# A change to a kernel

A Trainium2 kernel in raw Bass. Each change is traced through the code before it is run; then its result is given, and at the end why.

## The inputs

From the reference program:

~~~python
kernel_name = 'mk_conv_seq_d2_conv_nhwc64_r4_99efa2'
~~~

The reference program's inputs, by name, type and shape:

~~~text
x: float32 [4, 64, 64, 16]
L0_conv_g1: float32 [16]
L0_conv_b1: float32 [16]
L0_conv_g2: float32 [16]
L0_conv_b2: float32 [16]
L0_conv_w_te: float32 [16, 32]
L0_conv_b_te: float32 [32]
L0_conv_w_fc: float32 [64, 64]
L0_conv_b_fc: float32 [64]
L0_conv_w_tp: float32 [32, 16]
L0_conv_b_tp: float32 [16]
L0_conv_w_fe: float32 [16, 32]
L0_conv_b_fe: float32 [32]
L0_conv_w_dw: float32 [3, 3, 1, 32]
L0_conv_b_dw: float32 [32]
L0_conv_w_fp: float32 [32, 16]
L0_conv_b_fp: float32 [16]
L1_conv_w_hidden: float32 [16, 192]
L1_conv_w_qkv: float32 [3, 3, 192, 192]
L1_conv_w_out: float32 [64, 16]
L1_conv_ln1_scale: float32 [16]
L1_conv_ln1_bias: float32 [16]
L1_conv_ln2_scale: float32 [64]
L1_conv_ln2_bias: float32 [64]
~~~

## The kernel

This version passes the check below. Parts that the changes do not touch are left out, as marked.

~~~python
from contextlib import ExitStack
import numpy as np
import concourse.bass as bass
from concourse import mybir
F32, BF16 = mybir.dt.float32, mybir.dt.bfloat16
ACT = mybir.ActivationFunctionType
ALU = mybir.AluOpType
AX = mybir.AxisListType
P = 128
NB, S, C = 4, 64, 16
G2 = NB // 2
H0 = 32
U = S // 2 + 1
S2 = S + 2
HID = 192
# ... lines 16 to 23 left out
UV = U * S
EPS0, EPS1 = 1e-3, 1e-6
NX = 4
NW = S // NX
WJ = NX + 2
KW = WJ * C + WJ
WARM = 7
FPN = 96
def columns(*sizes):
    at, place = 0, {}
    for name, n in sizes:
        place[name] = (at, at + n)
        at += n
    return place, at
FIRST, NFIRST = columns(("f1c", 2 * U), ("f1s", 2 * U), ("mask", 2 * NB), ("sign", 1))
MORE, NMORE = columns(("dre", S), ("dim", S), ("selre", S), ("selim", S), ("nselim", S), ("ev", 2 * S), ("e2", P), ("ident", P),
# ... lines 40 to 45 stand in the diff
                    ("bfe", H0), ("dw", 3 * NX * H0), ("wfp", FPN), ("wo", 2 * C), ("b_tp", C), ("b_fp", C), ("hid", 2 * H0))
def constants():
    first, more, taps = np.zeros((P, NFIRST)), np.zeros((P, NMORE)), np.zeros((C, NTAPC))
    def put(name, a):
        for place, k in ((FIRST, first), (MORE, more), (TAPC, taps)):
            if name in place:
                lo, hi = place[name]
                k[:a.shape[0], lo:hi] = a.reshape(a.shape[0], hi - lo)
    n = np.arange(S)
    th = 2 * np.pi * np.outer(n, np.arange(U)) / S
    eye2 = np.eye(2)
    put("f1c", np.einsum("ab,yu->aybu", eye2, np.cos(th)).reshape(P, 2 * U))
    put("f1s", np.einsum("ab,yu->aybu", eye2, -np.sin(th)).reshape(P, 2 * U))
# ... lines 59 to 62 left out
    mask = np.zeros((2, NB, C, 2, NB))
    for b in range(NB):
# ... lines 65 to 67 left out
    put("mask", mask.reshape(P, 2 * NB))
    sign = np.ones((P, 1))
    sign[3 * H0:] = -1
    put("sign", sign)
    sel = np.zeros((2, NB, 2, C, NB, C))
    for r in range(2):
        for b in range(NB):
# ... lines 75 to 80 left out
    w[:U] = 2
    w[0] = w[U - 1] = 1
# ... lines 83 to 100 left out
    fr, fi, ir, ii = map(by_pixel, (fr, fi, ir, ii))
# ... lines 102 to 105 left out
    put("rep", np.concatenate([np.tile(np.eye(C), (1, WJ)), np.zeros((C, WJ))], 1))
# ... lines 107 to 136 left out
    for dy in range(3):
# ... lines 138 to 149 left out
def two_blocks(nc, x, weights, wqkv, first, more, taps, ones_rows, norm2, out):
    with ExitStack() as ctx:
        def sb(name, shape, dtype=F32):
            return ctx.enter_context(nc.sbuf_tensor(name, shape, dtype))
        def sem(name):
            return ctx.enter_context(nc.semaphore(name))
        psum = ctx.enter_context(nc.psum_tensor("psum", [P, 8 * 512], F32))
        bank = [psum[:, 512 * i:512 * i + 512] for i in range(8)]
        padded = nc.dram_tensor("padded", (SLOTS, C, NB, 8 * S2), F32, kind="Internal").ap()
        parts = nc.dram_tensor("parts", (NB, 8, 3, C, 8 * S2), BF16, kind="Internal").ap()
        kf, km, kt, wt = sb("kf", [P, NFIRST]), sb("km", [P, NMORE]), sb("kt", [C, NTAPC]), sb("wt", [P, NWTS])
        def const(name, rows=P):
            for place, k in ((FIRST, kf), (MORE, km), (TAPC, kt), (WTS, wt)):
                if name in place:
                    lo, hi = place[name]
                    return k[0:min(rows, k.shape[0]), lo:hi]
        def vec(name, rows=P):
            n = WTS["vecs"][0] + VECS.index(name)
            return wt[0:rows, n:n + 1]
        xt = sb("xt", [P, G2, S, C])
        x1 = sb("x1", [P, G2, S, C])
        x2 = sb("x2", [P, G2, S, C])
        xc = sb("xc", [P, G2, S, C])
        sq = sb("sq", [P, G2, S, C])
        zp = sb("zp", [P, G2, S2, C])
        st = sb("st", [P, G2, 4, S])
        spec = sb("spec", [P, 2 * UV])
        f1 = spec[:, 0:UV].rearrange("p (u b c) -> p u b c", u=U, b=NB)
        hc = spec[:, UV:2 * UV]
        tr = sb("tr", [P, G2, 2, 10, S2])
        UW = S * S2
        arena = sb("arena", [P, 4 * UW])
        sp = arena[:, 0:UV]
        gl = arena[:, 2176:2176 + 4096].rearrange("p (i b n) -> p i b n", i=2, b=NB)
        ht = arena[:, 6272:6272 + 4096].rearrange("p (u n) -> p u n", u=S)
        yy = arena[:, 10368:10368 + 2048].rearrange("p (j q x) -> p j q x", j=4, q=8)
        uw = arena[:, 0:NW * NB * S2].rearrange("p (t b y) -> p t b y", t=NW, b=NB)
        gd = arena[:, 4224:4224 + NW * NB * S].rearrange("p (t b y) -> p t b y", t=NW, b=NB)
# ... lines 188 to 190 left out
        smix = sb("smix", [P, 2 * NB])
        wmix1 = sb("wmix1", [P, NB, 2, 2 * H0])
        hb = sb("hb", [H0, 2])
        wmix2 = sb("wmix2", [P, 2 * C])
        feg = sb("feg", [C, H0])
        brep = sb("brep", [C, KW])
        wdw = sb("wdw", [KW, 3, NX, H0])
# ... lines 198 to 215 left out
        oc = flat(zp)[:, 0:3 * 512].rearrange("p (i n) -> p i n", i=3)
        oq = flat(zp)[:, 3 * 512:4 * 512]
        qkv = [a.rearrange("p (e t n) -> p e t n", e=2, t=4) for a in
               (spec[:, 0:8 * HID], spec[:, 8 * HID:16 * HID], flat(sq)[:, 0:8 * HID], flat(x1)[:, 0:8 * HID])]
        fin = flat(sq)[:, 8 * HID:8 * HID + 512].rearrange("p (i n) -> p i n", i=2)
        ot = xt
        weighted_v = [[spec[:, 8 * HID * q + 512 * r:8 * HID * q + 512 * r + 512] for r in range(2)] for q in range(2)]
# ... lines 223 to 230 stand in the diff
        fe_ready, mix_ready, wdw_ready, wo_ready = map(sem, "fe_ready mix_ready wdw_ready wo_ready".split())
# ... lines 232 to 238 stand in the diff
        dw_mm, gelu2, fp_mm, x2_done = sem("dw_mm"), sem("gelu2"), sem("fp_mm"), sem("x2_done")
        tr_mm, tr_ev = sem("tr_mm"), sem("tr_ev")
        st_dma = [sem(f"st_dma{b}") for b in range(NB)]
        st9_dma = [sem(f"st9_dma{b}") for b in range(NB)]
        part_act, part_dve = sem("part_act"), sem("part_dve")
        im_ld = [[sem(f"im_ld{b2}{th}") for th in range(2)] for b2 in range(2)]
        tiled, qkv_mm, qkv_ev = sem("tiled"), sem("qkv_mm"), sem("qkv_ev")
        f_mm, k_ev, prod, o_mm = sem("f_mm"), sem("k_ev"), sem("prod"), sem("o_mm")
        o_summed, o_centred, o_squared, o_var, o_sd, o_norm, gated = map(sem, "o_summed o_centred o_squared o_var o_sd o_norm gated".split())
        yt_mm, yt_ev, pj_mm, pj_ev, out_add, out_st = map(sem, "yt_mm yt_ev pj_mm pj_ev out_add out_st".split())
        ld_n2, tiled9 = sem("ld_n2"), sem("tiled9")
        gv_ready, bv_ready, weighted = sem("gv_ready"), sem("bv_ready"), sem("weighted")
        block = ctx.enter_context(nc.Block())
        def spans(n):
            return slice(512 * n, min(512 * n + 512, UV))
        def planes(g):
            return sq[:, g].rearrange("p x c -> p (x c)").rearrange("p (c x) -> p c x", c=C)
        def f1_bank(j):
            return bank[(0, 1, 2, 3, 4, 0, 1, 2)[j]]
        def f1_evac(copy, j):
            g, c4 = divmod(j, 4)
# ... lines 260 to 266 stand in the diff
            return copy(uw[0:WJ * C, 4 * t4:4 * t4 + 4, 2 * g:2 * g + 2, 1:S + 1], src)
        def xs(h):
            return slice(S // 2 * h, S // 2 * (h + 1))
        def half_no(k, g, h):
            return 2 * (G2 * k + g) + h + 1
        def parts_ready(b):
            return b + 3 + 2 * (b // 2)
# ... lines 274 to 277 left out
        def tr_bank(g, i):
            return bank[(0, 6)[g] + i]
        def x1_bank(j):
            return bank[4 + j]
        def where(n):
            j, r = divmod(n, 4)
            w, b2 = divmod(j, 2)
# ... lines 285 to 289 left out
        def gather_into(copy, dst, src, e, n):
            g, th, b2, p, yh = where(n)
            for h in range(2):
                a = src[:, 1 - b2, :, 4 * th + 2 * p + h, 4 * e * yh:4 * e * yh + 4 * e].rearrange("p x (t y) -> p t x y", t=4)
                o = copy(dst[:, n % 2, 2 * h:2 * h + 2].rearrange("p a (q x y) -> p (a q) x y", q=2, x=8), a)
            return o
        def unit_cols(u):
            w, p = divmod(u, 2)
            x0 = 32 * (w % 2) + 16 * p
            return w // 2, slice(x0, x0 + 16)
# ... lines 300 to 303 left out
        def o_bank(i):
            return bank[4 + i % 2]
        def f_banks(m):
            return (bank[2], bank[3]) if m < 31 else (bank[0], bank[1])
# ... lines 308 to 310 left out
        def yt_bank(i):
            return bank[6 if i < 15 else 0]
        def unit_bank(u):
            return bank[7 if u < 7 else 1]
        def fin_of(u):
            return fin if u < 7 else fin_last
        def gd_of(j):
            g, t4 = divmod(j, 4)
            return gd[:, 4 * t4:4 * t4 + 4, 2 * g:2 * g + 2, :]
# ... lines 320 to 327 stand in the diff
            sp_.wait_ge(wfold_ready, 1)
            for t in range(FULL):
                j, e = divmod(t, 2)
                dx, dy = divmod(t, 3)
                row = GROUPS[dy][0] + C * dx
                sp_.dma_start(wc[row:row + C, :], wfold[32 * j:32 * j + C, HID * e:HID * e + HID]).then_inc(wc_ld, 16)
            sp_.wait_ge(w9_split, 1)
            for r, (_, part) in enumerate(SPLIT):
                sp_.dma_start(wc9[C * r:C * r + C, :], w9s[:, part, :]).then_inc(wc_ld, 16)
            sp_.wait_ge(m2_mm, 5)
            sp_.dma_start(uw[WJ * C:KW, :, :, :].rearrange("p t b y -> p (t b y)"), ones_rows).then_inc(ld_ones, 16)
            def store_padded(b):
                g, b2 = divmod(b, 2)
                sp_.wait_ge(tr_ev, 2 * (g + 1))
                for s0, s1, lane, t0 in ((1, 9, 0, 1), (0, 1, 7, 0), (9, 10, 0, 2)):
                    sp_.dma_start(padded[s0:s1, :, b, :].rearrange("s c n -> (s c) n"),
                                  tr[C * lane:C * (lane + s1 - s0), g, b2, t0:t0 + 8, :].rearrange("p t y -> p (t y)")).then_inc(st_dma[b], 16)
            def store_parts(b):
                sp_.wait_ge(part_dve, parts_ready(b))
                for s0, s1, lane, t0 in LANES[0:1 if b == 0 else 2]:
                    for i in range(3):
                        sp_.dma_start(parts[b, s0 - 2:s1 - 2, i], tr9[C * lane:C * (lane + s1 - s0), b % 2, i, t0:t0 + 8, :]
                                      .rearrange("p t y -> p (t y)")).then_inc(st9_dma[b], 16)
            def load_taps(b, th, done):
                t0, t1 = 4 * th, 4 * th + 4
                at, w = S2 * t0, S2 * (t1 - t0) - 2
                sp_.wait_ge(st_dma[b], 16 * PAD_STORES)
                slots = padded.rearrange("s c b n -> (s c) b n")
                for dy, (row, n) in enumerate(GROUPS):
                    dst = ui[row:row + n, 1 - b % 2].rearrange("p x t y -> p x (t y)")[:, :, at:at + w]
                    src = bass.AP(padded.tensor, slots[0:1, b, dy + at:dy + at + w].offset, [[NB * 8 * S2, n], [C * NB * 8 * S2, 8], [1, w]])
                    sp_.dma_start(dst, src).then_inc(done, 16)
            def load_last(b, th, done):
                t0, t1 = 4 * th, 4 * th + 4
                at, w = S2 * t0, S2 * (t1 - t0) - 2
                sp_.wait_ge(st9_dma[b], 16 * PART_STORES)
                rows = parts[b].rearrange("s i c n -> (i c) s n")
                for row, n in GROUPS:
                    dst = ui9[row:row + n, 1 - b % 2].rearrange("p x t y -> p x (t y)")
                    sp_.dma_start(dst[:, :, at:at + w], rows[0:n, :, 2 + at:2 + at + w]).then_inc(done, 16)
# ... lines 368 to 375 left out
            sp_.wait_ge(fp_mm, 8)
# ... lines 377 to 382 left out
            for th in range(2):
                for b2 in range(2):
                    sp_.wait_ge(tiled, 8 * th + 4 * b2 + 4)
                    sp_.wait_ge(tiled9, 8 * th + 4 * b2 + 4)
                    load_chunk(1, th, b2)
            ov = out.rearrange("(g b) y x c -> g (b y) x c", g=G2)
            for u in range(8):
                g, cols = unit_cols(u)
                sp_.wait_ge(out_add, u + 1)
                sp_.dma_start(ov[g, :, cols, :], ot[:, g, cols, :]).then_inc(out_st, 16)
            sp_.wait_ge(out_st, 16 * 8)
        @block.gpsimd
        def _(pool):
            pool.memset(eps[:, 0:1], EPS0).then_inc(ready0, 1)
            pool.memset(eps[:, 1:2], EPS1).then_inc(ready0, 1)
            pool.memset(ht[:, U:U + 8, :], 0.0).then_inc(ready0, 1)
            pool.memset(zp[:, :, 0:S2:S2 - 1, :], 0.0).then_inc(zp_zero, 1)
            pool.wait_ge(ld_first, 16)
            pool.wait_ge(ld_w, 16)
            pool.tensor_scalar(smix[:, :], const("mask"), vec("g1"), None, ALU.mult).then_inc(smix_done, 1)
            pool.memset(tr[:, :, :, :, :], 0.0).then_inc(tr_zero, 1)
            pool.memset(tr9[:, :, :, :, :], 0.0).then_inc(zero9, 1)
            def per_channel(name):
                return const(name).rearrange("p (a c) -> p a c", a=1).broadcast_to([P, S // 2, C])
# ... lines 407 to 411 left out
            def split(left, a, part, signal):
                pool_link(pool.tensor_copy(part[0], a))
                pool_link(pool.tensor_tensor(left, a, part[0], ALU.subtract))
                pool_link(pool.tensor_copy(part[1], left))
                pool.tensor_tensor(part[2], left, part[1], ALU.subtract).then_inc(signal, 1)
            pool.wait_ge(w9_ready, 1)
            split(w9[:, 1, :], w9[:, 0, :], [w9s[:, i, :] for i in range(3)], w9_split)
            for g in range(G2):
                for h in range(2):
                    pool.wait_ge(centred, half_no(0, g, h))
                    pool.tensor_tensor(xt[:, g, xs(h)], xt[:, g, xs(h)], per_channel("b_tp"), ALU.add).then_inc(xb_done, 1)
            pool.wait_ge(m2_mm, 5)
            pool.memset(uw[0:WJ * C, :, :, 0:S2:S2 - 1], 0.0).then_inc(uw_zero, 1)
            for g in range(G2):
                for h in range(2):
                    pool.wait_ge(centred, half_no(1, g, h))
                    pool.tensor_tensor(x1[:, g, xs(h)], x1[:, g, xs(h)], per_channel("b_fp"), ALU.add).then_inc(x1b_done, 1)
            def along(i):
                return ln2[:, i:i + 1, :].broadcast_to([P, 8, CH])
            pool.wait_ge(ld_n2, 16)
            def gate(i):
                y = oc[:, i % 3].rearrange("p (t c) -> p t c", t=8)
                pool.wait_ge(o_norm, i + 1)
                pool_link(pool.tensor_tensor(y, y, along(0), ALU.mult))
                pool_link(pool.tensor_tensor(y, y, along(1), ALU.add))
                pool.tensor_tensor(y, y, v_of(i), ALU.mult).then_inc(gated, 1)
            def weigh(i):
                pool.wait_ge(qkv_ev, 2 * i + 2)
                pool.wait_ge(gated, i - 1)
                for r, ready in enumerate((gv_ready, bv_ready)):
                    pool.tensor_tensor(weighted_v[i - 14][r].rearrange("p (t c) -> p t c", t=8), v_of(i), along(r), ALU.mult).then_inc(ready, 1)
            for i in range(13):
                gate(i)
            weigh(14)
            gate(13)
            weigh(15)
# ... lines 448 to 454 stand in the diff
                act.activation(eps[:, 2 + len(tables):3 + len(tables)], eps[:, 0:1], func)
                tables.append(func)
            def square(k, g, halves=(0, 1)):
                for h in halves:
                    act.wait_ge(centred, half_no(k, g, h))
                    act.activation(sq[:, g, xs(h)], xc[:, g, xs(h)], ACT.Square).then_inc(squared, 1)
            def deviation(k, g, halves=(0, 1)):
                for h in halves:
                    act.wait_ge(var_sum, half_no(k, g, h))
                    act.activation(st[:, g, 2, xs(h)], st[:, g, 1, xs(h)], ACT.Sqrt, bias=eps[:, k // 2:k // 2 + 1],
# ... lines 465 to 477 left out
            square(0, 0)
            deviation(0, 0)
            square(0, 1)
            deviation(0, 1)
            for j in (1, 3):
                act.wait_ge(f1_mm, j + 1)
                f1_evac(act.copy, j).then_inc(f1_act, 1)
            act.wait_ge(ld_w, 16)
            act.wait_ge(ld_taps, 16)
            act.activation(feg[:, :], const("fe", C), ACT.Copy, scale=vec("g2", C)).then_inc(fe_ready, 1)
            act.activation(brep[:, :], const("onessel", C), ACT.Copy, scale=vec("b2", C)).then_inc(fe_ready, 1)
            act.wait_ge(ld_first, 16)
            act.activation(wmix2[:, :], const("tp"), ACT.Copy, scale=const("sign")).then_inc(mix_ready, 1)
            act.wait_ge(smix_done, 1)
            act.wait_ge(te_mm, 1)
            for b in range(NB):
                for s in range(2):
                    act.activation(wmix1[:, b, s, :], bank[7][:, 0:2 * H0], ACT.Copy,
                                   scale=smix[:, NB * s + b:NB * s + b + 1]).then_inc(mix_ready, 1)
            act.activation(hb[:, 0:1], bank[7][0:H0, 64:65], ACT.Identity, bias=vec("b_te", H0)).then_inc(act_chain, 1)
            act.wait_ge(act_chain, 1)
            act.activation(hb[:, 1:2], hb[:, 0:1], ACT.Copy, scale=float(S * S)).then_inc(mix_ready, 1)
            for j in (5, 7):
                act.wait_ge(f1_mm, j + 1)
                f1_evac(act.copy, j).then_inc(f1_act, 1)
            act.wait_ge(wc_mm, 1)
            act.copy(w9[:, 0, :], bank[5][0:C, 0:HID]).then_inc(w9_ready, 1)
            act.copy(wfold[:, :], bank[6][:, 0:2 * HID]).then_inc(wfold_ready, 1)
            load_table(ACT.Gelu)
            for n in range(5):
                w = spans(n).stop - spans(n).start
                for turn, b in enumerate(QUADS):
                    act.wait_ge(m1_mm, NB * n + turn + 1)
                    if n >= 2:
                        act.wait_ge(m2_mm, n - 1)
# ... lines 513 to 521 stand in the diff
                for j in (2 * h, 2 * h + 1):
                    act.wait_ge(w_mm, j + 1)
                    w_evac(act.copy, j).then_inc(w_act, 1)
                square(1, 1, (h,))
            deviation(1, 1)
            for g in range(G2):
                load_table(ACT.Gelu)
                for j in range(4 * g, 4 * g + 4):
# ... lines 530 to 541 left out
                    act.activation(gd_of(j), bank[4 + j % 4][:, :].rearrange("p (t b y) -> p t b y", t=4, b=2),
                                   ACT.Gelu, bias=vec("b_dw")).then_inc(gelu2, 1)
                load_table(ACT.Sqrt)
                square(2, g, (0,))
# ... lines 546 to 549 left out
                square(2, g, (1,))
# ... lines 551 to 616 left out
        @block.vector
        def _(dve):
            done = [0]
            def link(ins_):
                ins_.then_inc(chain, 1)
                done[0] += 1
                dve.wait_ge(chain, done[0])
            def bc(a):
# ... lines 625 to 638 stand in the diff
            def split(g, i, images=(0, 1)):
                dve.wait_ge(tr_mm, 2 * g + 2)
                for b2 in images:
                    dve.wait_ge(part_act, 4 * g + 2 * i + b2 + 1)
                    if i == 0:
                        dve.tensor_tensor(left_of(g, b2), tr[:, g, b2, 1:9, 1:S + 1], part_of(0, b2), ALU.subtract).then_inc(part_dve, 1)
                    else:
                        dve.tensor_tensor(part_of(2, b2), left_of(g, b2), part_of(1, b2), ALU.subtract).then_inc(part_dve, 1)
            def bordered(g):
                for i in range(2):
# ... lines 649 to 656 stand in the diff
            centre(1, 0, xt)
            normalise(0, 0, planes(0).rearrange("p c x -> p x c"))
            centre(1, 1, xt)
            variance(0, 1)
            normalise(0, 1, planes(1).rearrange("p c x -> p x c"))
            for j in range(0, 8, 2):
                dve.wait_ge(f1_mm, j + 1)
# ... lines 664 to 699 stand in the diff
                    t4 = j % 4
                    tx = lambda a: a[:, g, 16 * t4:16 * t4 + 16, :].rearrange("p (t x) c -> p t (x c)", t=4)
                    if t4 == 0:
                        dve.wait_ge(x1b_done, 2 * g + 1)
                    if t4 == 2:
                        dve.wait_ge(x1b_done, 2 * g + 2)
                    dve.wait_ge(fp_mm, j + 1)
                    dve.tensor_tensor(tx(x2), bank[j][:, 0:4 * FPN].rearrange("p (t n) -> p t n", t=4)[:, :, 0:NX * C],
                                      tx(x1), ALU.add).then_inc(x2_done, 1)
                    if j % 2 == 1:
                        dve.wait_ge(x2_done, j + 1)
                        centre(g, t4 // 2, x2)
                variance(2, g)
                if g == 0:
                    normalise(2, 0, xc[:, 0])
# ... lines 715 to 718 left out
                    split(0, 0)
                    split(0, 1, (0,))
                    dve.wait_ge(w_mm, 8)
                    w_evac(dve.tensor_copy, 7).then_inc(w_dve, 1)
                    split(0, 1, (1,))
# ... lines 724 to 730 left out
            def per_group(a):
                return a.rearrange("p (t a) -> p t a", a=1).broadcast_to([P, 8, CH])
            def product(m):
# ... lines 734 to 736 left out
                dve.tensor_tensor(pr[:, m % 2], f_half(m, 0), kh[:, m % 2], ALU.mult).then_inc(prod, 1)
            def o_sum(i):
                dve.wait_ge(o_mm, 2 * i + 2)
                dve.tensor_reduce(out=stat[:, i % 2, 0, :], in_=groups(o_bank(i)), axis=AX.X, op=ALU.add).then_inc(o_summed, 1)
            def o_centre(i):
# ... lines 742 to 744 left out
                dve.scalar_tensor_tensor(out=groups(oc[:, i % 3]), in0=per_group(stat[:, i % 2, 0, :]), scalar=-1.0 / CH, in1=groups(o_bank(i)),
                                         op0=ALU.mult, op1=ALU.add).then_inc(o_centred, 1)
            def o_variance(i):
                dve.wait_ge(o_squared, i + 1)
                dve.tensor_reduce(out=stat[:, i % 2, 1, :], in_=groups(oq if i < 15 else oq_last), axis=AX.X, op=ALU.add).then_inc(o_var, 1)
            def o_scale(i, signal):
                y, s = groups(oc[:, i % 3]), stat[:, i % 2]
                dve.wait_ge(o_sd, i + 1)
                link(dve.reciprocal(s[:, 3, :], s[:, 2, :]))
                dve.tensor_tensor(y, y, per_group(s[:, 3, :]), ALU.mult).then_inc(signal, 1)
            def o_weigh(i):
                y = oc[:, i % 3]
                dve.wait_ge(gv_ready, i - 13)
                link(dve.tensor_tensor(y, y, weighted_v[i - 14][0], ALU.mult))
            def finish(u):
                g, cols = unit_cols(u)
                res = lambda a: a[:, g, cols, :].rearrange("p (h x) c -> p x h c", h=2)
                dve.wait_ge(pj_ev, u + 1)
                link(dve.transpose(fin_of(u)[:, 1], fin_of(u)[:, 0]))
                dve.tensor_tensor(res(ot), fin_of(u)[:, 1].rearrange("p (x h c) -> p x h c", x=8, h=2), res(x2), ALU.add).then_inc(out_add, 1)
            gather(0)
            for n in range(32):
                if n == 7:
                    for i in range(2):
                        split(1, i)
                if n + 1 < 32:
                    gather(n + 1)
                if n == 0:
                    normalise(2, 1, xc[:, 1])
# ... lines 774 to 802 left out
        def _(pe):
            mm = pe.matmul
            def keep_warm(times, a, free=6, cols=512):
                for _ in range(times):
                    mm(bank[free][:, 0:cols], a[:, 0:P], a[:, 0:cols], start=True, stop=True)
            pe.wait_ge(ready0, 3)
            keep_warm(WARM, ht[:, U:U + 8, :].rearrange("p u n -> p (u n)"))
            pe.wait_ge(ld_w, 16)
            fc = const("fc", H0).rearrange("h (r n) -> h r n", r=2)
            for r in range(2):
                mm(bank[7][64 * r:64 * r + 64, 0:2 * H0], const("teT", H0), fc[:, r, :], start=True, stop=True)
            mm(bank[7][0:H0, 64:65], const("te", C), vec("b1", C), start=True, stop=True).then_inc(te_mm, 1)
# ... lines 815 to 823 stand in the diff
                for j in range(4):
                    for q in range(2):
                        mm(bank[6][32 * j:32 * j + 32, 0:2 * HID], hid[:, q, :], wq[:, q, 2 * j:2 * j + 2, :].rearrange("p t n -> p (t n)"),
                           start=(q == 0), stop=(q == 1))
# ... lines 828 to 833 stand in the diff
                if j == 4:
                    conv_weights()
                if j == 5:
                    pe.wait_ge(f1_dve, 1)
                if j == 6:
                    pe.wait_ge(f1_act, 1)
                if j == 7:
                    pe.wait_ge(f1_dve, 2)
                pe.wait_ge(z_done, half_no(0, g, 1))
                for c in range(4):
                    for r, name in enumerate(("f1c", "f1s")):
# ... lines 845 to 866 stand in the diff
                w = spans(n).stop - spans(n).start
                pe.wait_ge(gelu1, NB * n + NB)
                if n >= 1:
                    pe.wait_ge(m2_ev, n)
# ... lines 871 to 901 stand in the diff
                if n >= 2:
                    ht_step(n - 2)
# ... lines 904 to 910 stand in the diff
                for j in range(2 * g, 2 * g + 2):
                    for c in range(8):
                        for b2 in range(2):
                            col = C * (2 * g + b2) + 8 * (j % 2) + c
                            for part in range(2):
                                at = 64 * b2 + 32 * part
                                last = mm(bank[j][at:at + 32, S * c:S * c + S], ht[:, part:part + 32, col],
                                          const("ev")[:, S * part:S * part + S], start=True, stop=True)
                    last.then_inc(i1_mm, 1)
            def inverse_y(g):
                pe.wait_ge(i1_dve, 1)
                pe.wait_ge(i1_act, 1 + 2 * g)
                for j in range(2 * g, 2 * g + 2):
                    cols = slice(32 * (j % 2), 32 * (j % 2) + 32)
# ... lines 925 to 938 stand in the diff
                        x0 = NX * (4 * t4 + t)
# ... lines 940 to 946 stand in the diff
                    pe.wait_ge(x1_done, t4 + 1)
                else:
                    if t4 < 2:
                        pe.wait_ge(w_act, j + 1)
                    else:
# ... lines 952 to 957 stand in the diff
            def project(j):
                g, t4 = divmod(j, 4)
                pe.wait_ge(gelu2, j + 1)
                for t in range(4):
                    last = mm(bank[j][:, FPN * t:FPN * (t + 1)], gd[:, 4 * t4 + t, 2 * g:2 * g + 2, :].rearrange("p b y -> p (b y)"),
                              const("wfp"), start=True, stop=True)
                last.then_inc(fp_mm, 1)
            def channel_major(g):
                for i in range(2):
                    pe.wait_ge(z_done, half_no(2, g, i))
                    for t in range(4):
                        x0 = 8 * (4 * i + t)
# ... lines 970 to 980 stand in the diff
            for j in range(1, 4):
                project(j)
            windows(1)
            depthwise(4)
            channel_major(0)
            depthwise(5)
            depthwise(6)
            project(4)
            depthwise(7)
            for j in range(5, 8):
                project(j)
            keep_warm(5, km, 2)
            pe.wait_ge(tr_ev, 2)
            pe.wait_ge(wc_ld, 16 * (FULL + len(SPLIT)))
            def conv(n):
# ... lines 996 to 999 left out
                for first, stationary, moving in ((True, tile, wc), (False, tile9_bf, wc9)):
                    for a in range(2):
                        for h in range(2):
                            last = mm(bank[a][:, HID * h:HID * h + HID], stationary[:, n % 2, 2 * h + a, :], moving[:, :],
                                      start=first and h == 0, stop=not first, skip_group_check=True)
                last.then_inc(qkv_mm, 1)
            def forward(m):
# ... lines 1007 to 1009 left out
                for part, name in enumerate(("fq", "fk")):
                    for q in range(2):
                        rows = slice(64 * q, 64 * q + 64)
                        last = mm(f_banks(m)[q][:, 256 * part:256 * part + 256], const(name)[rows],
                                  qkv[m // 2 % 4][rows, m % 2, :, CH * part:CH * part + CH], start=True, stop=True)
                last.then_inc(f_mm, 1)
            def inverse(m):
                i, e = divmod(m, 2)
# ... lines 1018 to 1020 left out
                for q in range(2):
                    last = mm(o_bank(i)[64 * q:64 * q + 64, 256 * e:256 * e + 256], const("inv4"), pr[:, m % 2, q, :], start=True, stop=True)
                last.then_inc(o_mm, 1)
            def turn(i):
# ... lines 1025 to 1029 left out
                for t in range(4):
                    last = pe.transpose(yt_bank(i)[:, P * t:P * t + P], oc[:, i % 3, P * t:P * t + P], const("ident"))
                last.then_inc(yt_mm, 1)
            def turn_bias(i):
# ... lines 1034 to 1036 left out
                for t in range(4):
                    mm(yt_bank(i)[:, P * t:P * t + P], weighted_v[i - 14][1][:, P * t:P * t + P], const("ident"),
                       start=(t == 0), stop=False, skip_group_check=True)
            def turn_weighted(i):
                pe.wait_ge(weighted, i - 13)
                for t in range(4):
                    last = mm(yt_bank(i)[:, P * t:P * t + P], oc[:, i % 3, P * t:P * t + P], const("ident"),
                              start=False, stop=True, skip_group_check=True)
                last.then_inc(yt_mm, 1)
            def unit(u):
# ... lines 1047 to 1050 left out
                for b2 in range(2):
                    for e in range(2):
                        q = 2 * b2 + e
                        last = mm(unit_bank(u)[32 * q:32 * q + 32, 0:256], const("wo"), yt[:, 2 * b2 + p, e, :], start=True, stop=True)
                last.then_inc(pj_mm, 1)
# ... lines 1056 to 1098 left out
~~~

## The check

Each version is built for the chip and then run in the instruction-level simulator with its race detector on. The run must end, and the outputs must be finite and agree with the reference within bounds. A version can fail by a data race, a semaphore race, a deadlock, NaN or inf, wrong values, a read of memory that it has not written, or a refusal by the build. The simulator fills memory that was never written with NaN and refuses most reads of bytes that still belong to an earlier tile.

## Change 1, to the kernel above

~~~diff
--- before.py
+++ after.py
@@ -40,6 +40,7 @@
                       ("fq", P), ("fk", P), ("inv4", CH))
 TAPC, NTAPC = columns(("rep", KW), ("onessel", KW), ("one1", KW))
 QUADS = (0, 2, 1, 3)
+MIX_BANKS = (7, 3, 4, 0, 1, 5, 6, 7, 3, 4, 0, 1, 5, 7, 3, 4, 0, 1, 5, 7)
 SPLIT = [(d, w) for w in range(3) for d in range(3) if (d, w) != (2, 2)]
 VECS = "b_te b1 g1 b_fc g2 b2 b_dw ln1_scale ln1_bias".split()
 WTS, NWTS = columns(("teT", NB * C), ("te", H0), ("fc", 4 * H0), ("fc2", 4 * H0), ("vecs", len(VECS)), ("tp", 2 * C), ("fe", H0),
@@ -223,8 +224,9 @@
         spent = tile[:, :, :, :].rearrange("p i t n -> p (i t n)")
         fin_last = spent[:, 0:512].rearrange("p (i n) -> p i n", i=2)
         oq_last = spent[:, 512:1024]
-        ld_x0, ld_x1, ld_first, ld_more, ld_taps, ld_w, ld_q, ld_ones = map(
-            sem, "ld_x0 ld_x1 ld_first ld_more ld_taps ld_w ld_q ld_ones".split())
+        ld_x0 = [sem(f"ld_x0{h}") for h in range(2)]
+        ld_x1, ld_first, ld_more, ld_taps, ld_w, ld_q, ld_ones = map(
+            sem, "ld_x1 ld_first ld_more ld_taps ld_w ld_q ld_ones".split())
         ready0, zero9, tr_zero = sem("ready0"), sem("zero9"), sem("tr_zero")
         smix_done, te_mm, dw_w_mm, wc_mm, wfold_ready, w9_ready, w9_split, wc_ld = map(
             sem, "smix_done te_mm dw_w_mm wc_mm wfold_ready w9_ready w9_split wc_ld".split())
@@ -232,7 +234,7 @@
         chain, act_chain, pool_chain = sem("chain"), sem("act_chain"), sem("pool_chain")
         centred, squared, var_sum, sd_done, z_done = map(sem, "centred squared var_sum sd_done z_done".split())
         f1_mm, f1_dve, f1_act, f2_mm, f2_ev = map(sem, "f1_mm f1_dve f1_act f2_mm f2_ev".split())
-        m1_half, m1_mm, gelu1, m2_mm, m2_ev, ht_mm, ht_ev = map(sem, "m1_half m1_mm gelu1 m2_mm m2_ev ht_mm ht_ev".split())
+        m1_bias, m1_half, m1_mm, gelu1, m2_mm, m2_ev, ht_mm, ht_ev = map(sem, "m1_bias m1_half m1_mm gelu1 m2_mm m2_ev ht_mm ht_ev".split())
         i1_mm, i1_dve, i1_act, i2_mm, x1_done = map(sem, "i1_mm i1_dve i1_act i2_mm x1_done".split())
         xb_done, zp_zero, x1b_done, uw_zero = map(sem, "xb_done zp_zero x1b_done uw_zero".split())
         w_mm, w_act, w_dve = sem("w_mm"), sem("w_act"), sem("w_dve")
@@ -260,7 +262,11 @@
             src = f1_bank(j)[:, 0:4 * 2 * U].rearrange("p (c b u) -> p c b u", c=4, b=2)
             return copy(f1[:, :, 2 * g:2 * g + 2, 4 * c4:4 * c4 + 4].rearrange("p u b c -> p c b u"), src)
         def mix_bank(n, turn):
-            return bank[(4, 5, 6, 7, 0, 1)[(NB * n + turn) % 6]]
+            return bank[MIX_BANKS[NB * n + turn]]
+        def f2_bank(n):
+            return bank[(0, 1, 2, 5, 6)[n]]
+        def ht_bank(m):
+            return bank[3 if m == 3 else 6]
         def w_evac(copy, j):
             g, t4 = divmod(j, 4)
             src = bank[t4][0:WJ * C, :].rearrange("p (t b y) -> p t b y", t=4, b=2)
@@ -320,8 +326,10 @@
         @block.sync
         def _(sp_):
             xin = x.rearrange("(g b) y x c -> g (b y) x c", g=G2)
-            sp_.dma_start(xt[:, 0], xin[0]).then_inc(ld_x0, 16)
+            for h in range(2):
+                sp_.dma_start(xt[:, 0, xs(h)], xin[0][:, xs(h), :]).then_inc(ld_x0[h], 16)
             sp_.dma_start(xt[:, 1], xin[1]).then_inc(ld_x1, 16)
+            sp_.dma_start(wt[:, :], weights).then_inc(ld_w, 16)
             sp_.dma_start(km[:, :], more).then_inc(ld_more, 16)
             sp_.dma_start(wq[:, :, :, :].rearrange("p q t n -> p q (t n)"), wqkv).then_inc(ld_q, 16)
             sp_.dma_start(ln2[:, :, :].rearrange("p i c -> p (i c)"), norm2).then_inc(ld_n2, 16)
@@ -448,7 +456,6 @@
         @block.scalar
         def _(act):
             act.dma_start(kf[:, :], first).then_inc(ld_first, 16)
-            act.dma_start(wt[:, :], weights).then_inc(ld_w, 16)
             act.dma_start(kt[:, :], taps).then_inc(ld_taps, 16)
             tables = []
             def load_table(func):
@@ -513,9 +520,11 @@
                     act.activation(gl[:, n % 2, b, 0:w], mix_bank(n, turn)[:, 0:w], ACT.Gelu, bias=vec("b_fc")).then_inc(gelu1, 1)
             load_table(ACT.Sqrt)
             for j in (1, 2, 3):
+                if j == 2:
+                    square(1, 0, (0,))
                 act.wait_ge(i1_mm, j + 1)
                 act.copy(yy[:, j].rearrange("p q x -> p (q x)"), bank[j][:, :]).then_inc(i1_act, 1)
-            square(1, 0)
+            square(1, 0, (1,))
             deviation(1, 0)
             act.wait_ge(m2_mm, 5)
             for h in range(2):
@@ -625,14 +634,16 @@
                 return a.rearrange("p (x a) -> p x a", a=1).broadcast_to([P, S // 2, C])
             def centre(g, h, src):
                 link(dve.tensor_reduce(out=st[:, g, 0, xs(h)], in_=src[:, g, xs(h)], axis=AX.X, op=ALU.add))
+                spread(g, h, src)
+            def spread(g, h, src):
                 dve.scalar_tensor_tensor(out=xc[:, g, xs(h)], in0=bc(st[:, g, 0, xs(h)]), scalar=-1.0 / C, in1=src[:, g, xs(h)],
                                          op0=ALU.mult, op1=ALU.add).then_inc(centred, 1)
-            def variance(k, g):
-                for h in range(2):
+            def variance(k, g, halves=(0, 1)):
+                for h in halves:
                     dve.wait_ge(squared, half_no(k, g, h))
                     dve.tensor_reduce(out=st[:, g, 1, xs(h)], in_=sq[:, g, xs(h)], axis=AX.X, op=ALU.add).then_inc(var_sum, 1)
-            def normalise(k, g, dst):
-                for h in range(2):
+            def normalise(k, g, dst, halves=(0, 1)):
+                for h in halves:
                     dve.wait_ge(sd_done, half_no(k, g, h))
                     link(dve.reciprocal(st[:, g, 3, xs(h)], st[:, g, 2, xs(h)]))
                     dve.tensor_tensor(dst[:, xs(h)], xc[:, g, xs(h)], bc(st[:, g, 3, xs(h)]), ALU.mult).then_inc(z_done, 1)
@@ -649,8 +660,8 @@
                     dve.wait_ge(tr_mm, 2 * g + i + 1)
                     dve.tensor_scalar(tr[:, g, :, 1 + 4 * i:5 + 4 * i, 1:S + 1], tr_bank(g, i)[:, :].rearrange("p (t b y) -> p b t y", t=4, b=2),
                                       vec("ln1_scale"), vec("ln1_bias"), ALU.mult, ALU.add).then_inc(tr_ev, 1)
-            dve.wait_ge(ld_x0, 16)
             for h in range(2):
+                dve.wait_ge(ld_x0[h], 16)
                 centre(0, h, xt)
             variance(0, 0)
             dve.wait_ge(ld_x1, 16)
@@ -664,36 +675,45 @@
                 f1_evac(dve.tensor_copy, j).then_inc(f1_dve, 1)
             for n in range(5):
                 dve.wait_ge(f2_mm, n + 1)
-                dve.tensor_copy(sp[:, spans(n)], bank[n][:, 0:spans(n).stop - spans(n).start]).then_inc(f2_ev, 1)
+                dve.tensor_copy(sp[:, spans(n)], f2_bank(n)[:, 0:spans(n).stop - spans(n).start]).then_inc(f2_ev, 1)
             for n in range(5):
                 w = spans(n).stop - spans(n).start
                 dve.wait_ge(m2_mm, n + 1)
                 dve.tensor_copy(hc[:, spans(n)], bank[2][:, 0:w]).then_inc(m2_ev, 1)
                 if n >= 1:
                     dve.wait_ge(ht_mm, n)
-                    dve.tensor_copy(ht[:, 8 * n - 8:8 * n, :].rearrange("p u n -> p (u n)"), bank[3][:, :]).then_inc(ht_ev, 1)
+                    dve.tensor_copy(ht[:, 8 * n - 8:8 * n, :].rearrange("p u n -> p (u n)"), ht_bank(n - 1)[:, :]).then_inc(ht_ev, 1)
             dve.wait_ge(ht_mm, 5)
-            dve.tensor_copy(ht[:, 32, :], bank[3][:, 0:S]).then_inc(ht_ev, 1)
+            dve.tensor_copy(ht[:, 32, :], ht_bank(4)[:, 0:S]).then_inc(ht_ev, 1)
             dve.wait_ge(i1_mm, 1)
             dve.tensor_copy(yy[:, 0].rearrange("p q x -> p (q x)"), bank[0][:, :]).then_inc(i1_dve, 1)
             dve.wait_ge(dw_w_mm, 1)
             dve.tensor_tensor(wdw[:, :, :, :].rearrange("p a b h -> p (a b) h"), const("dw", KW).rearrange("p (a h) -> p a h", h=H0),
-                              bank[6][0:KW, 0:H0].rearrange("p (a h) -> p a h", a=1).broadcast_to([KW, 3 * NX, H0]), ALU.mult).then_inc(wdw_ready, 1)
-            for g in range(G2):
-                dve.wait_ge(xb_done, 2 * g + 2)
-                for xh in range(2):
-                    j = 2 * g + xh
-                    cols = slice(32 * xh, 32 * xh + 32)
-                    dve.wait_ge(i2_mm, j + 1)
-                    o = dve.tensor_tensor(x1[:, g, cols, :], x1_bank(j)[:, :].rearrange("p (c x) -> p x c", c=C),
-                                          xt[:, g, cols, :], ALU.add)
-                    o.then_inc(x1_done, 1)
-                    dve.wait_ge(x1_done, j + 1)
-                    centre(g, xh, x1)
-                if g == 0:
-                    dve.wait_ge(zp_zero, 1)
-                variance(1, g)
-                normalise(1, g, zp[:, g, 1:S + 1])
+                              bank[7][0:KW, 0:H0].rearrange("p (a h) -> p a h", a=1).broadcast_to([KW, 3 * NX, H0]), ALU.mult).then_inc(wdw_ready, 1)
+            def x1_add(j):
+                g, xh = divmod(j, 2)
+                cols = slice(32 * xh, 32 * xh + 32)
+                dve.wait_ge(i2_mm, j + 1)
+                dve.tensor_tensor(x1[:, g, cols, :], x1_bank(j)[:, :].rearrange("p (c x) -> p x c", c=C),
+                                  xt[:, g, cols, :], ALU.add).then_inc(x1_done, 1)
+                dve.wait_ge(x1_done, j + 1)
+            dve.wait_ge(xb_done, 2)
+            x1_add(0)
+            centre(0, 0, x1)
+            x1_add(1)
+            link(dve.tensor_reduce(out=st[:, 0, 0, xs(1)], in_=x1[:, 0, xs(1)], axis=AX.X, op=ALU.add))
+            variance(1, 0, (0,))
+            spread(0, 1, x1)
+            dve.wait_ge(zp_zero, 1)
+            normalise(1, 0, zp[:, 0, 1:S + 1], (0,))
+            variance(1, 0, (1,))
+            normalise(1, 0, zp[:, 0, 1:S + 1], (1,))
+            dve.wait_ge(xb_done, 4)
+            for h in range(2):
+                x1_add(2 + h)
+                centre(1, h, x1)
+            variance(1, 1)
+            normalise(1, 1, zp[:, 1, 1:S + 1])
             dve.wait_ge(wc_ld, 16 * (FULL + len(SPLIT)))
             for g in range(G2):
                 for j in range(4 * g, 4 * g + 4):
@@ -815,9 +835,9 @@
             def depthwise_weights():
                 pe.wait_ge(ld_taps, 16)
                 pe.wait_ge(fe_ready, 2)
-                mm(bank[6][0:KW, 0:H0], const("rep", C), feg[:, :], start=True, stop=False)
-                mm(bank[6][0:KW, 0:H0], brep[:, :], const("fe", C), start=False, stop=False)
-                mm(bank[6][0:KW, 0:H0], const("one1", 1), const("bfe", 1), start=False, stop=True).then_inc(dw_w_mm, 1)
+                mm(bank[7][0:KW, 0:H0], const("rep", C), feg[:, :], start=True, stop=False)
+                mm(bank[7][0:KW, 0:H0], brep[:, :], const("fe", C), start=False, stop=False)
+                mm(bank[7][0:KW, 0:H0], const("one1", 1), const("bfe", 1), start=False, stop=True).then_inc(dw_w_mm, 1)
             def conv_weights():
                 pe.wait_ge(ld_q, 16)
                 hid = const("hid", HID // 2).rearrange("p (q n) -> p q n", q=2)
@@ -828,6 +848,7 @@
                 for q in range(2):
                     last = mm(bank[5][0:32, 0:HID], hid[:, q, :], wq[:, q, FULL, :], start=(q == 0), stop=(q == 1))
                 last.then_inc(wc_mm, 1)
+            keep_warm(1, ht[:, U:U + 8, :].rearrange("p u n -> p (u n)"))
             pe.wait_ge(ld_first, 16)
             for j in range(8):
                 g, c4 = divmod(j, 4)
@@ -845,22 +866,39 @@
                         last = mm(f1_bank(j)[64 * r:64 * r + 64, 2 * U * c:2 * U * (c + 1)], planes(g)[:, 4 * c4 + c, :], const(name),
                                   start=True, stop=True)
                 last.then_inc(f1_mm, 1)
+            pe.wait_ge(mix_ready, 10)
+            def mix_bias(turn):
+                mm(mix_bank(0, turn)[:, 0:1], const("fc2", H0), hb[:, 1:2], start=True, stop=True).then_inc(m1_bias, 1)
+            pe.wait_ge(f1_act, 2)
+            pe.wait_ge(f1_dve, 3)
+            for turn in range(3):
+                mix_bias(turn)
             pe.wait_ge(ld_more, 16)
             pe.wait_ge(f1_act, 4)
             pe.wait_ge(f1_dve, 4)
             for n in range(5):
+                if n == 3:
+                    pe.wait_ge(w9_ready, 1)
+                    pe.wait_ge(wfold_ready, 1)
                 for u in range(8 * n, min(8 * n + 8, U)):
                     for r, name in enumerate(("dre", "dim")):
-                        last = mm(bank[n][64 * r:64 * r + 64, S * (u % 8):S * (u % 8) + S],
+                        last = mm(f2_bank(n)[64 * r:64 * r + 64, S * (u % 8):S * (u % 8) + S],
                                   f1[:, u].rearrange("p b c -> p (b c)"), const(name), start=True, stop=True)
                 last.then_inc(f2_mm, 1)
+                if n == 3:
+                    pe.wait_ge(f2_ev, 1)
+                    mix_bias(3)
             def ht_step(m):
                 pe.wait_ge(m2_ev, m + 1)
-                if m >= 1:
-                    pe.wait_ge(ht_ev, m)
+                if m == 0:
+                    pe.wait_ge(gelu1, MIX_BANKS.index(6) + 1)
+                elif m == 3:
+                    pe.wait_ge(gelu1, 15)
+                else:
+                    pe.wait_ge(ht_ev, min(m, 3))
                 for u in range(8 * m, min(8 * m + 8, U)):
                     for r, name in enumerate(("selre", "selim") if u < U - 1 else ("nselim", "selre")):
-                        last = mm(bank[3][64 * r:64 * r + 64, S * (u % 8):S * (u % 8) + S],
+                        last = mm(ht_bank(m)[64 * r:64 * r + 64, S * (u % 8):S * (u % 8) + S],
                                   hc[:, S * u:S * u + S], const(name), start=True, stop=True)
                 last.then_inc(ht_mm, 1)
             def mix2(n):
@@ -871,31 +909,25 @@
                 for b in range(NB):
                     last = mm(bank[2][H0 * b:H0 * b + H0, 0:w], wmix2[:, :], gl[:, n % 2, b, 0:w], start=True, stop=True)
                 last.then_inc(m2_mm, 1)
-            pe.wait_ge(mix_ready, 10)
-            pe.wait_ge(w9_ready, 1)
-            pe.wait_ge(wfold_ready, 1)
             def mix1(n, again):
                 w = spans(n).stop - spans(n).start
                 for turn, b in enumerate(QUADS):
                     r = turn // 2 if not again else 1 - turn // 2
                     rows = slice(64 * r + 32 * (b // 2), 64 * r + 32 * (b // 2) + 32)
-                    before = NB * n + turn - 6
-                    if before >= 0 and not again:
-                        pe.wait_ge(gelu1, before + 1)
+                    at = NB * n + turn
+                    if MIX_BANKS[at] in MIX_BANKS[:at] and not again:
+                        pe.wait_ge(gelu1, max(i for i in range(at) if MIX_BANKS[i] == MIX_BANKS[at]) + 1)
                     last = mm(mix_bank(n, turn)[:, 0:w], wmix1[rows, b].rearrange("p s n -> p (s n)"), sp[rows, spans(n)],
                               start=(n > 0 and not again), stop=again, skip_group_check=(n == 0))
                     if again:
                         last.then_inc(m1_mm, 1)
                 if not again:
                     last.then_inc(m1_half, 1)
-            pe.wait_ge(f2_ev, 5)
-            for turn in range(NB):
-                last = mm(mix_bank(0, turn)[:, 0:1], const("fc2", H0), hb[:, 1:2], start=True, stop=True)
-            last.then_inc(m1_half, 1)
-            pe.wait_ge(m1_half, 1)
+            pe.wait_ge(m1_bias, NB)
             for n in range(5):
+                pe.wait_ge(f2_ev, 5 if n == 1 else n + 1)
                 mix1(n, False)
-                pe.wait_ge(m1_half, n + 2)
+                pe.wait_ge(m1_half, n + 1)
                 mix1(n, True)
                 if n >= 1:
                     mix2(n - 1)
@@ -904,7 +936,6 @@
             mix2(4)
             ht_step(3)
             ht_step(4)
-            depthwise_weights()
             pe.wait_ge(ht_ev, 5)
             pe.wait_ge(ready0, 3)
             def inverse_x(g):
@@ -925,14 +956,14 @@
                     src = yy[:, 2 * g:2 * g + 2, :, cols].rearrange("p j q x -> p (j q) x")
                     mm(x1_bank(j)[:, :], const("e2"), src, start=True, stop=True).then_inc(i2_mm, 1)
             inverse_x(0)
+            depthwise_weights()
             inverse_y(0)
             inverse_x(1)
             pe.wait_ge(wdw_ready, 1)
             inverse_y(1)
-            keep_warm(2, km, 3)
-            def windows(g):
-                pe.wait_ge(z_done, half_no(1, g, 1))
-                for t4 in range(4):
+            def windows(g, quads=range(4)):
+                for t4 in quads:
+                    pe.wait_ge(z_done, half_no(1, g, min(t4, 1)))
                     if g == 1:
                         pe.wait_ge(x2_done, t4 + 1)
                     for t in range(4):
@@ -940,7 +971,7 @@
                         last = pe.transpose(bank[t4][0:WJ * C, P * t:P * t + P], zp[:, g, x0:x0 + WJ, :].rearrange("p x c -> p (x c)"),
                                             const("ident"))
                     last.then_inc(w_mm, 1)
-            def depthwise(j):
+            def depthwise(j, between=()):
                 g, t4 = divmod(j, 4)
                 if g == 0:
                     pe.wait_ge(w_act, t4 + 1)
@@ -952,6 +983,8 @@
                         pe.wait_ge(w_dve, t4 - 1)
                     pe.wait_ge(gelu2, j - 3)
                 for dy in range(3):
+                    if dy == 2:
+                        windows(g, between)
                     last = mm(bank[4 + t4][:, :], wdw[:, dy].rearrange("p x h -> p (x h)"), uw[0:KW, 4 * t4:4 * t4 + 4, 2 * g:2 * g + 2, dy:dy + S],
                               start=(dy == 0), stop=(dy == 2))
                 last.then_inc(dw_mm, 1)
@@ -970,11 +1003,11 @@
                         last = pe.transpose(tr_bank(g, i)[:, P * t:P * t + P], xc[:, g, x0:x0 + 8, :].rearrange("p x c -> p (x c)"), const("ident"))
                     last.then_inc(tr_mm, 1)
             pe.wait_ge(i1_act, 3)
-            windows(0)
+            windows(0, (0,))
             pe.wait_ge(uw_zero, 1)
             pe.wait_ge(ld_ones, 16)
-            depthwise(0)
-            depthwise(1)
+            depthwise(0, (1,))
+            depthwise(1, (2, 3))
             depthwise(2)
             project(0)
             depthwise(3)
~~~

### Trace

1. Hunks in order.
 - `MIX_BANKS` is a table of 20 banks.
 - `ld_x0` becomes two semaphores and `m1_bias` is new.
 - `mix_bank`, `f2_bank` (0,1,2,5,6) and `ht_bank` (3 for m=3, else 6) choose banks.
 - The x load is halved, and the `wt` load moves from scalar to sync.
 - ACT places `square(1, 0, (0,))` between the `yy` copies.
 - DVE splits `centre` into a reduce plus `spread`, gives `variance`/`normalise` a `halves` argument, and unrolls the x1 stage.
 - The depthwise weight product moves to bank 7, behind `inverse_x(0)`.
 - PE gains one warm matmul, `mix_bias`, and new waits in the mix, f2 and ht steps.
 - `windows` takes quads and runs inside `depthwise`; one `keep_warm` is removed.

2. Loads. Half h writes `xt[:, 0, xs(h)]` and increments its own `ld_x0[h]`; DVE waits on it before `centre(0, h, xt)`. Pool touches xt only after `centred`. The `wt` load still raises `ld_w` to 16, which Pool, ACT and PE await. Any other use of `ld_x0` in omitted lines cannot be judged.

3. The extra warm matmul writes bank 6 from `ht[:, U:U+8]`, zeroed under `ready0` 3. `conv_weights` writes bank 6 later on the same PE, and nobody reads the warm result.

4. Is each bias bank free? Turns 0,1,2 use banks 7,3,4. Bank 7's ACT readers all precede `mix_ready` 10 (1 wmix2 + 8 wmix1 + 1 hb). Bank 3 held f1 j=3, ACT's second evacuation: `f1_act` 2. Bank 4 held j=4, DVE's third: `f1_dve` 3. Turn 3 uses bank 0, which f2 n=0 filled; `pe.wait_ge(f2_ev, 1)` covers its copy. Could PE wait forever on `mix_ready`? ACT reaches it needing `ready0` 2, `centred` 4, `var_sum` 4, `te_mm`, `smix_done`, loads and f1_mm 4, all earlier.

5. f2 banks. Banks 0,1,2 are covered by `f1_act` 4 and `f1_dve` 4. Banks 5 and 6 hold w9 and wfold products; before n=3, PE waits `w9_ready` and `wfold_ready`. ACT gets there after f1 j=7, already issued, so no cycle arises.

6. Bias accumulation at n=0. Each bias matmul has start=True, which per the Trainium skill's PSUM page clears the written bits of the whole bank over all touched quadrants; it sets column 0. `mix1(0, False)` then has start=False: it adds on column 0 and overwrites elsewhere, and `again` adds. No matmul enters 7, 3, 4 or 0 between: the remaining f2 writes go to 1,2,5,6. Bias is row tile 0 while the rows of turns 1, 2 and 3 start at 32, 64 and 96, so different row tiles could meet in a bank; `pe.wait_ge(m1_bias, NB)` closes this, since each bias matmul increments it.

7. `m1_half` lost the bias increment. It now reaches 1 after `mix1(0, False)`, and the wait is n+1: 1,2,...,5. It matches.

8. Operand readiness: n=0 waits `f2_ev` 1 and reads `spans(0)`; n=1 waits 5, which frees banks 1,5,6 and all of sp. Values 3,4,5 later are already met. mix2(0) writes bank 2 after that.

9. Reuse waits. Index 7 (bank 7) waits gelu1 1. Indices 8 to 11 (3,4,0,1) wait 2,3,4,5. Indices 12 to 15 (5,7,3,4) wait 6,8,9,10. Indices 16 to 19 (0,1,5,7) wait 11,12,13,14. Each is last user plus one. Progress: gelu1 10 lies in ACT's n=2, needing m2_mm 1 from mix2(0), issued before mix1(2). gelu1 14 lies in n=3, needing m2_mm 2 from mix2(1), issued before mix1(4).

10. ht steps. Bank 6 is mix index 6 only; m=0 waits `MIX_BANKS.index(6) + 1` = 7. m=1 and m=2 wait ht_ev 1 and 2. m=3 goes to bank 3, last mix index 14, and waits gelu1 15. m=4 returns to bank 6, last held by m=2, and waits min(4,3)=3. DVE reads `ht_bank(n-1)` for m=0..3 and `ht_bank(4)` last, so the names agree.

11. Depthwise weights in bank 7. Last mix user is index 19, gelu1 20; mix2(4) waited that. DVE reads bank 7 after `dw_w_mm`. `inverse_y(1)` writes x1 banks 6 and 7: 7 is guarded by `pe.wait_ge(wdw_ready, 1)`, 6 by ht_ev 5. DVE's `i1_dve` increment precedes its dw wait, and PE issues the weights before needing i1_dve.

12. Does ACT's early square deadlock? It waits centred 5. That needs x1_add(0), i2_mm 1, hence inverse_y(0), which needs i1_act 1: the j=1 copy, done before the square. The remaining copies give i1_act 3 for inverse_y(1), and inverse_x(1) does not wait on ACT.

13. DVE x1 stage, by values: centred 5; x1_add(1); linked reduce; squared 5 gives var_sum 5; `spread` gives centred 6. ACT squares half 1 and then takes deviation half 0 (sd_done 5). DVE normalises half 0 (z_done 5), waits squared 6, gives var_sum 6; sd_done 6; z_done 6. No ring forms. The statistic read by `spread` is ordered by `link`. Pool's b_fp add on half 0 follows centred 5, and DVE then touches half 1 only; half 1's add waits centred 6, raised after its last read. For g=1, `xb_done` 4 precedes x1_add(2).

14. Windows. t4=0 reads zp columns 0..17; half 0 writes 1..32, so z_done 5 suffices, and column 0 is under `zp_zero`, awaited before. t4=1 reads up to column 33, in half 1, and min(1,1) selects z_done 6. The last quad uses half 1 too, plus the memset border. g=1 uses 7 and 8, with x2_done kept. Banks 0..3 were drained under i1_dve 1 and i1_act 3.

15. Windows inside depthwise. depthwise(0) accumulates in bank 4 while a transpose fills bank 1: another bank, so its bits are untouched. depthwise(1) in bank 5 encloses banks 2 and 3. depthwise(0) needs only w_act 1; depthwise(1) needs w_act 2 from w_mm 2, issued inside depthwise(0); depthwise(2) needs w_act 3 after ACT's square on centred 7, which DVE reaches with no PE wait beyond i2_mm 3. Empty `between` issues nothing.

16. The removed `keep_warm(2, km, 3)` carried no wait. New matmul operands keep fp32, legal partitions and at most one bank.

17. No fault was found. The riskiest new access is `mix_bias(3)` into bank 0 amid f2, closed by `pe.wait_ge(f2_ev, 1)`; next is the bank 3 ht step, closed by `pe.wait_ge(gelu1, 15)`. The forecast is that the version will pass.

Verdict before the run: it passes the check (chance of passing: 88 in 100).

### Result

The version passed the check. It also gave the right result on a Trainium2 chip.

## Why change 1 passed

A near version failed with a semaphore race:

~~~text
SemaphoreRace: DVE (I-974) waits for semaphore $100 ld_x0 >= 16, which can be met by SP (I-52) (incremented it to 16) and also by SP (I-53) (incremented it to 32): on hardware the wait may pass after either.
~~~

From that version to this one:

~~~diff
--- before.py
+++ after.py
@@ -225,6 +225,7 @@
         fin_last = spent[:, 0:512].rearrange("p (i n) -> p i n", i=2)
         oq_last = spent[:, 512:1024]
-        ld_x0, ld_x1, ld_first, ld_more, ld_taps, ld_w, ld_q, ld_ones = map(
-            sem, "ld_x0 ld_x1 ld_first ld_more ld_taps ld_w ld_q ld_ones".split())
+        ld_x0 = [sem(f"ld_x0{h}") for h in range(2)]
+        ld_x1, ld_first, ld_more, ld_taps, ld_w, ld_q, ld_ones = map(
+            sem, "ld_x1 ld_first ld_more ld_taps ld_w ld_q ld_ones".split())
         ready0, zero9, tr_zero = sem("ready0"), sem("zero9"), sem("tr_zero")
         smix_done, te_mm, dw_w_mm, wc_mm, wfold_ready, w9_ready, w9_split, wc_ld = map(
@@ -327,5 +328,5 @@
             xin = x.rearrange("(g b) y x c -> g (b y) x c", g=G2)
             for h in range(2):
-                sp_.dma_start(xt[:, 0, xs(h)], xin[0][:, xs(h), :]).then_inc(ld_x0, 16)
+                sp_.dma_start(xt[:, 0, xs(h)], xin[0][:, xs(h), :]).then_inc(ld_x0[h], 16)
             sp_.dma_start(xt[:, 1], xin[1]).then_inc(ld_x1, 16)
             sp_.dma_start(wt[:, :], weights).then_inc(ld_w, 16)
@@ -661,5 +662,5 @@
                                       vec("ln1_scale"), vec("ln1_bias"), ALU.mult, ALU.add).then_inc(tr_ev, 1)
             for h in range(2):
-                dve.wait_ge(ld_x0, 16 * h + 16)
+                dve.wait_ge(ld_x0[h], 16)
                 centre(0, h, xt)
             variance(0, 0)
~~~

The place most easily broken is the split load of `xt[:, 0]`. DVE must read half 0 in `centre(0, 0, xt)` only when the first DMA has landed. This version writes `.then_inc(ld_x0[h], 16)` and `dve.wait_ge(ld_x0[h], 16)`, so each semaphore has one DMA that can raise it and its full 16 means that half is in SBUF.

In the near version both DMAs raised one `ld_x0`, and the waits were `16 * h + 16`. The message ties to this: DVE (I-974) waits for 16, which SP (I-52) or SP (I-53) can meet. The h=0 wait is the one for 16. Issue on one queue orders neither completion. The Trainium skill's DMA page says that completion is not FIFO per issuing engine, and that with two DMAs in flight on one semaphore a count can be filled by the later DMA's engines; its rule is one semaphore per in-flight slot. Message and page agree. The near version on a chip: not run.

The other risk, the new bank table, also holds. Bank 0 takes its bias only after `pe.wait_ge(f2_ev, 1)`, and reused mix banks wait for `gelu1` at last user plus one, for example index 19 waits 14.

The trace in hindsight. The forecast was right. Step 2 decided the tied risk: it noted that half h increments its own `ld_x0[h]` and that DVE waits on it before `centre(0, h, xt)`. It did not say why one shared semaphore would fail. Recounted, the reuse waits of step 9 (1; 2 to 5; 6, 8, 9, 10; 11 to 14), the ht waits of step 10 (7, 1, 2, 15, 3) and the centred and z_done values of steps 12 to 14 all match the code. One statement of step 15 is false: it says that `depthwise(0)` needs only `w_act` 1, but for g=0 `depthwise` also waits `pe.wait_ge(x1_done, t4 + 1)`. The slip is harmless: `x1_done` 1 and 2 precede the `z_done` 5 that the first window awaits, and `x1_done` 3 and 4 need only `xb_done` 4, `i2_mm` 3 and 4 and DVE's earlier work, none of which waits for a `depthwise`. Step 2 left open other uses of `ld_x0` in left-out lines; the passing run settles that none of them breaks the check.

To carry over. When one DMA load is split into pieces that are in flight together and awaited separately, check that each piece has its own semaphore, because a threshold on a shared one below their full sum does not identify which DMA has landed.
